# Per-tile prefetch of the residual rows in the attention and output phase

A Trainium2 kernel in raw Bass, reviewed for correctness before it was run.

## The reference

~~~python
import numpy as np
import jax
import jax.numpy as jnp
def _softmax(x, axis=-1):
    return jax.nn.softmax(x, axis=axis)
def _gelu(x):
    return jax.nn.gelu(x, approximate=True)
def _silu(x):
    return jax.nn.silu(x)
def _sigmoid(x):
    return jax.nn.sigmoid(x)
def _layernorm(x, axis=-1, eps=1e-05):
    m = jnp.mean(x, axis=axis, keepdims=True)
    v = jnp.var(x, axis=axis, keepdims=True)
    return (x - m) / jnp.sqrt(v + eps)
def _scatter_add(tgt, idx, src, axis=0):
    return tgt.at[idx].add(src)
def _segment_sum(src, seg, n):
    return jax.ops.segment_sum(src, seg, n)
kernel_name = 'mk_adaln_d1_jaxref_r4_ecb777'
def setup_inputs(seed: int=0):
    np.random.seed(seed)
    _w = jnp.asarray
    def _L0_attn_setup():
        import jax, jax.numpy as jnp
        import numpy as np
        D = 256
        INNER = 384
        S = 16
        K = 3
        BATCH = 4
        L = 1024
        key = jax.random.key(seed)
        ks = jax.random.split(key, 8)
        x = jax.random.normal(ks[0], (BATCH, L, D), jnp.float32)
        ln_w = jnp.ones((D,), jnp.float32)
        ln_b = jnp.zeros((D,), jnp.float32)
        W_in = (jax.random.normal(ks[1], (D, 2 * INNER), jnp.float32) / np.sqrt(D)).astype(jnp.float32)
        conv_w = (jax.random.normal(ks[2], (INNER, K), jnp.float32) * 0.3).astype(jnp.float32)
        A = (-0.5 * jnp.eye(S) + 0.02 * jax.random.normal(ks[3], (S, S), jnp.float32)).astype(jnp.float32)
        Bm = (jax.random.normal(ks[4], (S, INNER), jnp.float32) / np.sqrt(INNER)).astype(jnp.float32)
        Cm = (jax.random.normal(ks[5], (INNER, S), jnp.float32) / np.sqrt(INNER)).astype(jnp.float32)
        W_out = (jax.random.normal(ks[6], (INNER, D), jnp.float32) / np.sqrt(INNER)).astype(jnp.float32)
        return dict(x=x, ln_w=ln_w, ln_b=ln_b, W_in=W_in, conv_w=conv_w, A=A, Bm=Bm, Cm=Cm, W_out=W_out)
    _L0_attn_in = _L0_attn_setup()
    def _L0_ffn_setup():
        import jax, jax.numpy as jnp
        import numpy as np
        B, T, C, H, E, MIN_E = (4, 512, 256, 128, 16, 2)
        IS_CAUSAL = False
        def _forward(hidden_states, sim_matrix, gates, q_proj, k_proj, v_proj, o_proj):
            b, t, c = hidden_states.shape
            n = b * t
            x = hidden_states.reshape(n, c)
            xn = x / jnp.maximum(jnp.linalg.norm(x, axis=-1, keepdims=True), 1e-12)
            sn = sim_matrix / jnp.maximum(jnp.linalg.norm(sim_matrix, axis=0, keepdims=True), 1e-12)
            logits = xn @ sn - jax.nn.sigmoid(gates)
            gated = jax.nn.relu(logits)
            hard = (gated > 0).astype(gated.dtype)
            mask = gated + jax.lax.stop_gradient(hard - gated)
            inactive = jnp.sum(hard, axis=1) == 0
            _, fb_idx = jax.lax.top_k(logits, MIN_E)
            fb = jnp.zeros((n, logits.shape[1]), gated.dtype).at[jnp.arange(n)[:, None], fb_idx].set(1.0)
            put = jax.lax.stop_gradient(inactive[:, None].astype(gated.dtype) * fb)
            mask = mask * (1.0 - put) + put
            masked = jnp.where(mask > 0, gated, -jnp.inf)
            w = jax.nn.softmax(masked, axis=-1)
            def moe_proj(p):
                y = jnp.einsum('nc,ech->neh', x, p)
                return jnp.einsum('ne,neh->nh', w, y)
            q = moe_proj(q_proj).reshape(b, t, -1)
            k = moe_proj(k_proj).reshape(b, t, -1)
            v = moe_proj(v_proj).reshape(b, t, -1)
            h = q.shape[-1]
            scores = jnp.einsum('bth,bsh->bts', q, k) / jnp.sqrt(jnp.asarray(h, q.dtype))
            if IS_CAUSAL and t > 1:
                causal = jnp.tril(jnp.ones((t, t), bool))
                scores = jnp.where(causal[None], scores, -jnp.inf)
            attn = jax.nn.softmax(scores, axis=-1)
            o = jnp.einsum('bts,bsh->bth', attn, v).reshape(n, h)
            z = jnp.einsum('ne,nh->enh', w, o)
            out = jnp.einsum('enh,ehc->nc', z, o_proj)
            return out.reshape(b, t, c)
        key = jax.random.key(seed)
        ks = jax.random.split(key, 6)
        lim_qkv = float(np.sqrt(6.0 / (C + H)))
        inp = {'hidden_states': jax.random.normal(ks[0], (B, T, C), jnp.float32), 'sim_matrix': jax.random.normal(ks[1], (C, E), jnp.float32), 'gates': jnp.zeros((E,), jnp.float32), 'q_proj': jax.random.uniform(ks[2], (E, C, H), jnp.float32, -lim_qkv, lim_qkv), 'k_proj': jax.random.uniform(ks[3], (E, C, H), jnp.float32, -lim_qkv, lim_qkv), 'v_proj': jax.random.uniform(ks[4], (E, C, H), jnp.float32, -lim_qkv, lim_qkv), 'o_proj': jax.random.uniform(ks[5], (E, H, C), jnp.float32, -lim_qkv, lim_qkv)}
        return inp
    _L0_ffn_in = _L0_ffn_setup()
    _L0_c = _w((lambda *s: np.random.randn(*s).astype(np.float32) * 0.05)(1, 256))
    _L0_wmod = _w((lambda *s: np.random.randn(*s).astype(np.float32) * 0.05)(256, 6 * 256) * 256 ** (-0.5))
    _d = {'L0_attn_x': _L0_attn_in['x'], 'L0_attn_ln_w': _L0_attn_in['ln_w'], 'L0_attn_ln_b': _L0_attn_in['ln_b'], 'L0_attn_W_in': _L0_attn_in['W_in'], 'L0_attn_conv_w': _L0_attn_in['conv_w'], 'L0_attn_A': _L0_attn_in['A'], 'L0_attn_Bm': _L0_attn_in['Bm'], 'L0_attn_Cm': _L0_attn_in['Cm'], 'L0_attn_W_out': _L0_attn_in['W_out'], 'L0_ffn_sim_matrix': _L0_ffn_in['sim_matrix'], 'L0_ffn_gates': _L0_ffn_in['gates'], 'L0_ffn_q_proj': _L0_ffn_in['q_proj'], 'L0_ffn_k_proj': _L0_ffn_in['k_proj'], 'L0_ffn_v_proj': _L0_ffn_in['v_proj'], 'L0_ffn_o_proj': _L0_ffn_in['o_proj'], 'L0_c': _L0_c, 'L0_wmod': _L0_wmod}
    _x0 = _d['L0_attn_x']
    _d['L0_attn_x'] = jax.random.normal(jax.random.fold_in(jax.random.key(seed), 1), (1, 4096, 256), dtype=_x0.dtype)
    del _x0
    return _d
def reference(L0_attn_x, L0_attn_ln_w, L0_attn_ln_b, L0_attn_W_in, L0_attn_conv_w, L0_attn_A, L0_attn_Bm, L0_attn_Cm, L0_attn_W_out, L0_ffn_sim_matrix, L0_ffn_gates, L0_ffn_q_proj, L0_ffn_k_proj, L0_ffn_v_proj, L0_ffn_o_proj, L0_c, L0_wmod):
    def _L0_attn_ref(x, ln_w, ln_b, W_in, conv_w, A, Bm, Cm, W_out):
        import jax, jax.numpy as jnp
        import numpy as np
        D = 256
        INNER = 384
        S = 16
        K = 3
        BATCH = 4
        L = 1024
        seq = x.shape[1]
        mu = x.mean(-1, keepdims=True)
        var = ((x - mu) ** 2).mean(-1, keepdims=True)
        h = (x - mu) * jax.lax.rsqrt(var + 1e-05) * ln_w + ln_b
        proj = h @ W_in
        data, gate = (proj[..., :INNER], proj[..., INNER:])
        xp = jnp.pad(data, ((0, 0), (K - 1, 0), (0, 0)))
        conv = sum((xp[:, j:j + seq, :] * conv_w[:, j] for j in range(K)))
        u = jax.nn.silu(conv)
        M = jnp.eye(S, dtype=x.dtype) + A.T
        Bu = jnp.einsum('bti,si->tbs', u, Bm)
        def step(state, bu_t):
            s = state @ M + bu_t
            return (s, s)
        init = jnp.zeros((x.shape[0], S), x.dtype)
        _, states = jax.lax.scan(step, init, Bu)
        y = jnp.einsum('tbs,is->bti', states, Cm)
        out = jax.nn.sigmoid(gate) * y @ W_out
        return x + out
    def _L0_ffn_ref(hidden_states, sim_matrix, gates, q_proj, k_proj, v_proj, o_proj):
        import jax, jax.numpy as jnp
        import numpy as np
        B, T, C, H, E, MIN_E = (4, 512, 256, 128, 16, 2)
        IS_CAUSAL = False
        def _forward(hidden_states, sim_matrix, gates, q_proj, k_proj, v_proj, o_proj):
            b, t, c = hidden_states.shape
            n = b * t
            x = hidden_states.reshape(n, c)
            xn = x / jnp.maximum(jnp.linalg.norm(x, axis=-1, keepdims=True), 1e-12)
            sn = sim_matrix / jnp.maximum(jnp.linalg.norm(sim_matrix, axis=0, keepdims=True), 1e-12)
            logits = xn @ sn - jax.nn.sigmoid(gates)
            gated = jax.nn.relu(logits)
            hard = (gated > 0).astype(gated.dtype)
            mask = gated + jax.lax.stop_gradient(hard - gated)
            inactive = jnp.sum(hard, axis=1) == 0
            _, fb_idx = jax.lax.top_k(logits, MIN_E)
            fb = jnp.zeros((n, logits.shape[1]), gated.dtype).at[jnp.arange(n)[:, None], fb_idx].set(1.0)
            put = jax.lax.stop_gradient(inactive[:, None].astype(gated.dtype) * fb)
            mask = mask * (1.0 - put) + put
            masked = jnp.where(mask > 0, gated, -jnp.inf)
            w = jax.nn.softmax(masked, axis=-1)
            def moe_proj(p):
                y = jnp.einsum('nc,ech->neh', x, p)
                return jnp.einsum('ne,neh->nh', w, y)
            q = moe_proj(q_proj).reshape(b, t, -1)
            k = moe_proj(k_proj).reshape(b, t, -1)
            v = moe_proj(v_proj).reshape(b, t, -1)
            h = q.shape[-1]
            scores = jnp.einsum('bth,bsh->bts', q, k) / jnp.sqrt(jnp.asarray(h, q.dtype))
            if IS_CAUSAL and t > 1:
                causal = jnp.tril(jnp.ones((t, t), bool))
                scores = jnp.where(causal[None], scores, -jnp.inf)
            attn = jax.nn.softmax(scores, axis=-1)
            o = jnp.einsum('bts,bsh->bth', attn, v).reshape(n, h)
            z = jnp.einsum('ne,nh->enh', w, o)
            out = jnp.einsum('enh,ehc->nc', z, o_proj)
            return out.reshape(b, t, c)
        return _forward(hidden_states, sim_matrix, gates, q_proj, k_proj, v_proj, o_proj)
    x = L0_attn_x
    mod = (_silu(L0_c) @ L0_wmod).reshape(L0_c.shape[0], 6, 1, -1)
    sa, ca, ga, sb, cb, gb = (mod[:, 0], mod[:, 1], mod[:, 2], mod[:, 3], mod[:, 4], mod[:, 5])
    ga = (2 * (ga >= 0) - 1) * jnp.maximum(jnp.abs(ga), 0.25)
    gb = (2 * (gb >= 0) - 1) * jnp.maximum(jnp.abs(gb), 0.25)
    h = _layernorm(x, axis=-1) * (1 + ca) + sa
    x = x + ga * _L0_attn_ref(h, L0_attn_ln_w, L0_attn_ln_b, L0_attn_W_in, L0_attn_conv_w, L0_attn_A, L0_attn_Bm, L0_attn_Cm, L0_attn_W_out)
    h = _layernorm(x, axis=-1) * (1 + cb) + sb
    x = x + gb * _L0_ffn_ref(h, L0_ffn_sim_matrix, L0_ffn_gates, L0_ffn_q_proj, L0_ffn_k_proj, L0_ffn_v_proj, L0_ffn_o_proj)
    return x
_drawn_inputs = setup_inputs
def setup_inputs(seed=0):
    import zlib
    import numpy as np
    out = dict(_drawn_inputs(seed))
    spreads = {'L0_attn_ln_w': (1.0, 0.6), 'L0_attn_ln_b': (0.0, 0.8), 'L0_ffn_gates': (0.0, 0.8)}
    factors = {'L0_attn_W_in': 5.616,
     'L0_attn_conv_w': 5.661,
     'L0_attn_Bm': 4.931,
     'L0_attn_Cm': 4.936,
     'L0_attn_W_out': 4.845,
     'L0_ffn_sim_matrix': 8.0,
     'L0_ffn_q_proj': 8.0,
     'L0_ffn_k_proj': 8.0,
     'L0_ffn_v_proj': 8.0,
     'L0_ffn_o_proj': 8.0}
    for name, (base, spread) in spreads.items():
        noise = np.random.default_rng([zlib.crc32(name.encode()), seed]).standard_normal(out[name].shape)
        drawn = base * np.exp(spread * noise) if base else spread * noise
        out[name] = jnp.asarray(drawn.astype(out[name].dtype))
    for name, factor in factors.items():
        out[name] = (out[name] * factor).astype(out[name].dtype)
    return out
~~~

## The kernel before

This version passed the check below.

Parts that the change does not touch are left out, as marked.

~~~python
from contextlib import ExitStack
import concourse.bass as bass
from concourse import mybir
F32 = mybir.dt.float32
F32R = mybir.dt.float32r
ALU = mybir.AluOpType
ACT = mybir.ActivationFunctionType
AX_X = mybir.AxisListType.X
def adaln_block_kernel(nc, x, ln_w, ln_b, w_in, conv_w, a_mat, a_mat_t, bm_t, cm_t, w_out,
                       sim, gates, q_proj, k_proj, v_proj, o_proj, cond, wmod, out):
    P = 128
    N, C = x.shape
    KC = C // P
    INNER = w_in.shape[1] // 2
    FI = INNER // P
    S = a_mat.shape[0]
    TAPS = conv_w.shape[1]
    E, _, H = q_proj.shape
    BT = 512
    TT = BT // P
    NB = N // BT
    NT = N // P
    KG = N // BT
    H3 = 3 * H
    SCALE = float(H) ** -0.5
    assert NB * S == P and NB % 2 == 0 and NB >= 4 and FI == 3 and KC == 2 and TT == 4 and E == 16
    assert H == P
    GT = BT * S // P
    SCAN = BT.bit_length() - 1
    X2_COLS = TT * C
    x2_dram = nc.dram_tensor("x2_scratch", (N, C), F32).ap()
    qk_dram = nc.dram_tensor("qk_scratch", (P, 2, N), F32).ap()
    v_dram = nc.dram_tensor("v_scratch", (N, H), F32).ap()
    bu_dram = nc.dram_tensor("bu_scratch", (NB, P, GT), F32).ap()
    st_dram = nc.dram_tensor("state_scratch", (2, NB, P, GT), F32).ap()
    def tok_view(ap):
        return ap.rearrange("(n p) c -> p n c", p=P)
    def upto(i, p, per, k=0):
        return i * (2 * per) + (p * per + k)
    def wait(eng, sem, value):
        if not isinstance(value, int) or value > 0:
            eng.wait_ge(sem, value)
    class Link:
# ... lines 44 to 53 left out
    def slots(eng, body):
        body(0, 0, 2)
        body(0, 1, 2)
        with eng.Fori(1, NB // 2 - 1) as i:
            body(i, 0, 2)
            body(i, 1, 2)
        body(NB // 2 - 1, 0, 1)
        body(NB // 2 - 1, 1, 0)
    def following(i, p):
        return (i, 1) if p == 0 else (i + 1, 0)
    def before(i, p):
        return (i - 1, 1) if p == 0 else (i, 0)
    nc.disable_value_cache = True
    with ExitStack() as whole:
        def alloc(stack):
            def sb(name, shape, dt=F32):
                return stack.enter_context(nc.sbuf_tensor(name, shape, dt))
            return sb
        def sem(name):
            return whole.enter_context(nc.semaphore(name))
# ... lines 74 to 81 left out
        ps = whole.enter_context(nc.psum_tensor("ps", [P, 8, 512], F32))
# ... lines 83 to 122 left out
        WIN_COLS, XT_COLS = KC * 2 * INNER, KC * BT
# ... lines 124 to 271 left out
        STEPS = TT * E
        MOE_BANKS, QK_BANK = 4, 7
        X0, X1, X2 = 4, 5, 6
        DVE_A, DVE_B, POOL_A, POOL_B = 4, 23, 2, 2
        DVE_ROUTE = 46
        N_PARAMS = 10
        MAX_FROM, MAX_EARLY = 6, TT * (KG - 1)
        W_STAGE = [e % 3 if e < E - 4 else e % 2 for e in range(E)]
# ... lines 280 to 283 left out
        SCAN_AT = {1 + 2 * k: k for k in range(SCAN)}
        PE_TRANSPOSE_N2, PE_Y, PE_OUT, PE_PROJECT, PE_TRANSPOSE_H2, PE_LOGITS, PE_BU = 19, 24, 27, 31, 40, 44, 49
        DVE_PIECES = {
# ... lines 287 to 289 left out
        }
        def tiles(i, p, t=0, n=1):
            return bass.ds(i * (2 * TT) + p * TT + t, n)
        def late(i, p):
# ... lines 294 to 296 left out
        def pw_m(k, shift=0):
            return powers[:, k, pad - S * shift:pad - S * shift + P]
        with nc.Block() as block:
            @block.sync
            def _(sp):
                xv = tok_view(x)
                sp.dma_start(c_col[:], cond).then_inc(cond_in, 16)
                sp.dma_start(xt, xv[:, 0:TT, :]).then_inc(x_in, 16)
# ... lines 305 to 350 left out
                def x2_store(i, p):
                    sp.wait_ge(x2_ready, upto(i, p, 1, 1))
                    sp.dma_start(tok_view(x2_dram)[:, tiles(i, p, 0, TT), :], x2).then_inc(x2_out, 16)
                def x_load(i, p):
                    sp.wait_ge(r_ready, upto(i, p, 1, 0))
                    sp.dma_start(xt, xv[:, tiles(i, p, 0, TT), :]).then_inc(x_in, 16)
                load_w(0, 6)
                x_load(0, 1)
# ... lines 359 to 364 left out
                def slot(i, p, ahead):
                    if ahead >= 2:
                        x_load(i + 1, p)
                    if ahead >= 1:
                        states_round(*following(i, p))
                        x2_store(*following(i, p))
                    if ahead >= 2:
                        scan_load(i + 1, p)
# ... lines 373 to 397 left out
            def _(pool):
# ... lines 399 to 473 left out
                def slot(i, p, ahead):
                    if ahead:
                        pieces(ahead, following(i, p), (i + 1, p))
                slots(pool, slot)
            @block.scalar
            def _(act):
# ... lines 480 to 495 left out
                def hidden(i, p):
# ... lines 497 to 503 left out
                    ins.then_inc(ht_ready, 1)
                def data_out(i, p, first=False):
                    wait(act, conv_ready, upto(i, p, 1, 0))
                    wait(act, u_ready, upto(i, p, 1, 0))
# ... lines 508 to 547 left out
                def x_parts(i, p):
# ... lines 549 to 552 left out
                    wait(act, moe_mm, upto(i, p, STEPS, -STEPS))
                    if not (isinstance(i, int) and 2 * i + p == NB - 1):
                        act.wait_ge(proj_mm, upto(i, p, 2 * FI, 4 * FI))
                    nc.scalar.copy(xt_hi[p], src).then_inc(h2t_ready, 1)
# ... lines 557 to 581 left out
                split_w(0, 3)
                data_out(0, 0, first=True)
                gates_out(0, 0)
                conv_sigmoid(0, 0)
# ... lines 586 to 617 left out
                def slot(i, p, ahead):
                    if ahead:
                        pieces(ahead, following(i, p), (i + 1, p), lambda t: evacuate(i, p, t))
                    else:
                        act.wait_ge(q_in, 16)
# ... lines 623 to 639 left out
            def _(dve):
# ... lines 641 to 758 left out
                def route_piece(n, i, p):
# ... lines 760 to 820 left out
                    else:
                        link.wait()
                        nc.vector.tensor_copy(w_all[:, tiles(i, p, 0, TT), :], w_cur[:, p]).then_inc(w_ready, 1)
                NORM_PIECES, X2_PIECES, ROUTE_PIECES = 5, 5, 11
                def piece(n, kind, c, a, ahead):
# ... lines 826 to 935 left out
                def slot(i, p, ahead):
                    c, a = following(i, p), (i + 1, p)
                    dve.wait_ge(w_ready, upto(i, p, 1, 1))
                    for s in range(STEPS):
# ... lines 940 to 968 left out
            def _(pe):
# ... lines 970 to 983 left out
                def next_power(k):
                    pe.wait_ge(pow_ready, k)
                    m, mt = powers[:, k - 1, pad:], powers_t[:, (k - 1) % 2]
                    nc.tensor.matmul(ps[:, QK_BANK, 0:P], mt, m, start=True, stop=True)
                    nc.tensor.matmul(ps[:, QK_BANK, P:2 * P], m, mt, start=True, stop=True).then_inc(pow_mm, 1)
                def n2_transposes(i, p):
                    pe.wait_ge(n2_ready, upto(i, p, 1, 1))
# ... lines 991 to 994 left out
                    ins.then_inc(n2_transposed, 1)
                def project(f, i, p, early=False):
                    if f == 0:
                        pe.wait_ge(ht_lo_ready, upto(i, p, 1, 1))
# ... lines 999 to 1008 left out
                    ins.then_inc(proj_mm, 1)
                def input_term(i, p, first=False):
                    pe.wait_ge(u_ready, upto(i, p, 1, 1))
                    pe.wait_ge(proj_evac, upto(i, p, 2 * FI, 2 * FI))
                    if not first:
                        wait(pe, h2t_ready, upto(i, p, 1, 0))
                    for f in range(FI):
# ... lines 1016 to 1018 left out
                def carry_piece(i, p):
                    pe.wait_ge(h2t_ready, upto(i, p, 1, 0))
                    pe.wait_ge(s_parts_ready, upto(i, p, 1, 0))
                    nc.tensor.matmul(ps[0:S, X2, 0:1], powers[:, 0, pad + P - S:pad + P],
                                     scan_s[SCAN % 2][:, GT - 1:GT], start=True, stop=True).then_inc(carry_mm, 1)
                def scan_piece(k, i, p, first=False):
                    d = 1 << k
                    if k:
# ... lines 1027 to 1032 left out
                    if d < GT:
                        nc.tensor.matmul(dst[:, d:GT], pw_m(k), src[:, 0:GT - d], start=True, stop=True)
                        ins = nc.tensor.matmul(dst[:, 0:d], pw_m(k, 1), src[:, GT - d:GT], start=True, stop=True)
                    else:
                        ins = nc.tensor.matmul(dst, pw_m(k, d // GT), src[:], start=True, stop=True)
                    ins.then_inc(scan_mm, 1)
                def y_piece(i, p, ahead):
# ... lines 1040 to 1043 left out
                    for f in range(FI):
                        ins = nc.tensor.matmul(ps[:, X0 + f, :], cm_parts[:, f * P:(f + 1) * P], st_parts[:],
                                               start=True, stop=True)
                    ins.then_inc(y_mm, 1)
                def out_piece(i, p):
# ... lines 1049 to 1055 left out
                def h2_transposes(i, p):
                    pe.wait_ge(h2_ready, upto(i, p, 1, 1))
                    if not (isinstance(i, int) and 2 * i + p == NB - 1):
                        pe.wait_ge(proj_evac, upto(i, p, 2 * FI, 4 * FI))
                    for k in range(KC):
# ... lines 1061 to 1076 left out
                def max_piece(n):
# ... lines 1078 to 1083 left out
                    nc.tensor.matmul(ps[:, X0 + n % 2, :], q_hi[:, 0, t * P:(t + 1) * P], k_hi[:, g * BT:(g + 1) * BT],
                                     start=True, stop=True).then_inc(max_mm, 1)
                pe.wait_ge(mod_copied, 1)
                n2_transposes(0, 0)
# ... lines 1088 to 1099 left out
                for k in range(SCAN):
                    scan_piece(k, 0, 0, first=True)
                for f in range(FI):
                    project(f, 0, 1, early=True)
                pe.wait_ge(parts_ready, 1)
                pe.wait_ge(wout_ready, 1)
# ... lines 1106 to 1108 left out
                for f in range(FI, 2 * FI):
                    project(f, 0, 1, early=True)
                input_term(0, 1, first=True)
                pe.wait_ge(bu_ready, 2)
                h2_transposes(0, 0)
# ... lines 1114 to 1116 left out
                def slot(i, p, ahead):
                    c, a = following(i, p), (i + 1, p)
                    pe.wait_ge(xlo_ready, upto(i, p, 1, 1))
                    for s in range(STEPS):
# ... lines 1121 to 1129 left out
                        ins.then_inc(moe_mm, 1)
                        if s == 4 and not (isinstance(i, int) and 2 * i + p == 0):
                            qk_transposes(*before(i, p), TT - 1)
                        if e == 4 and t:
# ... lines 1134 to 1148 left out
                        if ahead >= 2:
# ... lines 1150 to 1153 left out
                            if r == PE_BU:
                                input_term(*a)
                        if not ahead and s >= MAX_FROM and (s - MAX_FROM) % 2 == 0 and (s - MAX_FROM) // 2 < MAX_EARLY:
                            max_piece((s - MAX_FROM) // 2)
                    if ahead == 0:
# ... lines 1159 to 1169 left out
        PB = 3
        pf = sb("pf", [P, PB, BT])
        p_hi = sb("p_hi", [P, PB, BT], F32R)
        p_lo = sb("p_lo", [P, PB, BT], F32R)
        p_sum = carve([2, BT], at=2 * N + 2 * BT)
        ot_hi = sb("ot_hi", [P, 2, BT], F32R)
        ot_lo = sb("ot_lo", [P, 2, BT], F32R)
        neg_max = sb("neg_max", [P, TT])
        shift_diag = sb("shift_diag", [P, 2, BT], F32R)
        act_half = sb("act_half", [P, PB, 2, C])
        w_out_s = sb("w_out_s", [P, 2, TT, E])
        y = carve([2, C], at=2 * N + 4 * BT)
        yo = carve([2, C], at=2 * N + 4 * BT + 2 * C)
        act_total = carve([2, C], at=2 * N + 4 * BT + 4 * C)
        x2b = sb("x2b", [P, TT, C])
        o_in = sem("o_in")
        k_lo_ready = sem("k_lo_ready")
        v_hi_ready = sem("v_hi_ready")
        v_lo_ready = sem("v_lo_ready")
        o_hi_ready = sem("o_hi_ready")
        o_lo_ready = sem("o_lo_ready")
        q_lo_ready = sem("q_lo_ready")
        neg_max_ready = sem("neg_max_ready")
        diag_ready = sem("diag_ready")
        o_scaled = sem("o_scaled")
        act_scaled = sem("act_scaled")
        act_summed = sem("act_summed")
        s_mm = sem("s_mm")
        pf_ready = sem("pf_ready")
        p_hi_ready = sem("p_hi_ready")
        p_lo_ready = sem("p_lo_ready")
        p_summed = sem("p_summed")
        pv_mm = sem("pv_mm")
        sum_mm = sem("sum_mm")
        inv_sum_ready = sem("inv_sum_ready")
        w_out_ready = sem("w_out_ready")
        ot_hi_ready = sem("ot_hi_ready")
        ot_lo_ready = sem("ot_lo_ready")
        o_mm = sem("o_mm")
        y_acc = sem("y_acc")
        yo_ready = sem("yo_ready")
        x2_in = sem("x2_in")
        tail_scaled = sem("tail_scaled")
        tail_summed = sem("tail_summed")
        tail_acc = sem("tail_acc")
        out_done = [sem("out_done0"), sem("out_done1")]
        S_BANK, MAX_BANK, O_BANK, Y_BANK = 0, 2, 3, 5
        MAX_BANKS = (MAX_BANK, 7)
        SUM_BANK = Y_BANK
        MAX_AT, n = {}, 0
        for j in range(NT):
            MAX_AT[j] = [n + m for m in range(2 if j % 5 == 4 else 1) if n + m < NT]
            n += len(MAX_AT[j])
        MAX_DONE = max(j for j in range(NT) if MAX_AT[j]) + 1
        O_FROM = NT - 11
        LAG = 2
        PAIRS = E // 2
        assert TT * PAIRS == NT and TT * KG == NT
        TAIL_BANKS = (5, 6, 0, 1, 2, 7)
        act_part = p_sum[:, 0].rearrange("p (a c) -> p a c", a=2)
        class Split:
            def __init__(self, act_pairs):
                self.act_pairs = act_pairs
                self.act_per_tile = len(act_pairs)
                self.dve_first = min(n for n in range(PAIRS) if n not in act_pairs)
                self.adds = 2 * len(act_pairs) - 1
                self.act_per_block = TT * len(act_pairs)
                self.dve_per_block = 2 * (NT - self.act_per_block)
            def by_act(self, j):
                return j % PAIRS in self.act_pairs
            def n_act(self, j):
                return sum(self.by_act(m) for m in range(j))
            def n_dve(self, j):
                return 2 * (j - self.n_act(j))
        MAIN, TAIL = Split((1, 4, 6)), Split((0, 2, 4, 6))
        def last_user(j):
            return j - PB + 1 if j >= PB else max(m for m in range(NT) if m % PB == j) + 1 - NT
        def cycle(eng, start, body, finish):
            start()
            body(0, 0, True, False)
            body(0, 1, False, False)
            with eng.Fori(1, NB // 2 - 1) as i:
                body(i, 0, False, False)
                body(i, 1, False, False)
            body(NB // 2 - 1, 0, False, False)
            body(NB // 2 - 1, 1, False, True)
            finish()
        with nc.Block() as block:
            @block.sync
            def _(sp):
                sp.wait_ge(k_lo_ready, NB)
                sp.dma_start(o_stage, o_proj.rearrange("e h c -> h e c")).then_inc(o_in, 16)
                ov = tok_view(out)
                def outputs(i, p):
                    wait(sp, yo_ready, upto(i, p, TT, 0))
                    sp.dma_start(x2b[:], tok_view(x2_dram)[:, tiles(i, p, 0, TT), :]).then_inc(x2_in, 16)
                    for t in range(TT):
                        sp.wait_ge(yo_ready, upto(i, p, TT, t + 1))
                        sp.dma_start(ov[:, tiles(i, p, t), :], yo[:, t % 2:t % 2 + 1, :]).then_inc(out_done[t % 2], 16)
                outputs(0, 0)
                outputs(0, 1)
                with sp.Fori(1, NB // 2) as i:
                    outputs(i, 0)
                    outputs(i, 1)
                for n in range(2):
                    sp.wait_ge(out_done[n], 16 * NB * TT // 2)
            @block.gpsimd
            def _(pool):
                def add_halves(i, p, j):
                    t, m = j // PAIRS, MAIN.n_act(j)
                    first = j % PAIRS == MAIN.act_pairs[0]
                    done = upto(i, p, TT * MAIN.adds, t * MAIN.adds + 2 * (m - t * MAIN.act_per_tile) - (not first))
                    halves = [act_half[:, m % PB, n] for n in range(2)]
                    total = act_total[:, t % 2]
                    pool.wait_ge(act_scaled, upto(i, p, MAIN.act_per_block, m + 1))
                    if first:
                        wait(pool, yo_ready, upto(i, p, TT, t - 1))
                        nc.gpsimd.tensor_tensor(total, halves[0], halves[1], ALU.add).then_inc(act_summed, 1)
                    else:
                        for n in range(2):
                            pool.wait_ge(act_summed, done + n)
                            nc.gpsimd.tensor_tensor(total, total, halves[n], ALU.add).then_inc(act_summed, 1)
                def finish_tile(i, p, t):
                    pool.wait_ge(y_acc, upto(i, p, MAIN.dve_per_block, MAIN.n_dve((t + 1) * PAIRS)))
                    pool.wait_ge(act_summed, upto(i, p, TT * MAIN.adds, (t + 1) * MAIN.adds))
                    wait(pool, out_done[t % 2], upto(i, p, 16 * TT // 2, 16 * (t // 2)))
                    nc.gpsimd.tensor_tensor(yo[:, t % 2], y[:, t % 2], act_total[:, t % 2], ALU.add
                                            ).then_inc(yo_ready, 1)
                def scale_o(n):
                    if n == 0:
                        pool.wait_ge(o_in, 16)
                    pair = slice(2 * n, 2 * n + 2)
                    nc.gpsimd.tensor_tensor(o_stage[:, pair], o_stage[:, pair],
                                            modv[:, 5:6, :].to_broadcast([P, 2, C]), ALU.mult).then_inc(o_scaled, 1)
                def low_v(g):
                    pool.wait_ge(v_hi_ready, g + 1)
                    keys = slice(g * TT, (g + 1) * TT)
                    nc.gpsimd.tensor_tensor(v_lo[:, keys], v_all[:, keys], v_hi[:, keys].bitcast(F32), ALU.subtract
                                            ).then_inc(v_lo_ready, 1)
                def body(i, p, first, last):
                    if first:
                        low_v(0)
                    for j in range(NT):
# ... lines 1313 to 1323 left out
                        if first and O_FROM - 1 <= j < O_FROM - 1 + E // 2:
                            scale_o(j - O_FROM + 1)
                        if not first:
                            if j >= LAG and MAIN.by_act(j - LAG):
                                add_halves(*before(i, p), j - LAG)
                            if j % PAIRS == LAG + 1 and j >= PAIRS:
                                finish_tile(*before(i, p), j // PAIRS - 1)
                    if not first:
                        for j in range(NT - LAG, NT):
                            if MAIN.by_act(j):
                                add_halves(*before(i, p), j)
                        finish_tile(*before(i, p), TT - 1)
                def finish():
                    done = 0
                    for j in range(NT):
                        if not TAIL.by_act(j):
                            continue
                        t, a = j // PAIRS, TAIL.n_act(j)
# ... lines 1342 to 1344 left out
                        if j % PAIRS == TAIL.act_pairs[0]:
                            wait(pool, yo_ready, NT - TT + t - 1 if t >= 2 else 0)
                            nc.gpsimd.tensor_tensor(total, halves[0], halves[1], ALU.add).then_inc(tail_summed, 1)
                            done += 1
# ... lines 1349 to 1355 left out
            def _(act):
# ... lines 1357 to 1385 left out
                def start():
# ... lines 1387 to 1390 left out
                    for n in range(2):
                        act.wait_ge(qk_out[n], 16 * NB * TT // 2)
                        act.wait_ge(v_out[n], 16 * (NB - 1) * TT // 2)
                def body(i, p, first, last):
                    more = not last and not (isinstance(i, int) and i == NB // 2 - 1)
                    for j in range(NT):
                        if more and j == PB:
# ... lines 1398 to 1400 left out
                        if first and O_FROM <= j < O_FROM + E // 2:
                            act.wait_ge(o_scaled, j - O_FROM + 1)
                            pair = slice(2 * (j - O_FROM), 2 * (j - O_FROM) + 2)
                            nc.scalar.copy(o_hi[:, pair], o_stage[:, pair]).then_inc(o_hi_ready, 1)
                        if not last and j == MAX_DONE + 2:
                            build_diag(*following(i, p))
                        act.wait_ge(s_mm, upto(i, p, NT, j + 1))
                        wait(act, p_summed, upto(i, p, NT, last_user(j)))
# ... lines 1409 to 1413 left out
                        nc.scalar.activation(p_hi[:, buf], ps[:, S_BANK + j % 2, :], ACT.Exp, scale=SCALE
                                             ).then_inc(p_hi_ready, 1)
                        if not first and j >= LAG and MAIN.by_act(j - LAG):
                            scale_half(*before(i, p), j - LAG)
                    if not first:
                        for j in range(NT - LAG, NT):
                            if MAIN.by_act(j):
# ... lines 1421 to 1426 left out
                def finish():
# ... lines 1428 to 1430 left out
                    for j in range(NT):
                        if not TAIL.by_act(j):
                            continue
                        t, a = j // PAIRS, TAIL.n_act(j)
# ... lines 1435 to 1446 left out
            def _(dve):
# ... lines 1448 to 1453 left out
                    keys = slice(g * BT, (g + 1) * BT)
                    nc.vector.tensor_tensor(k_lo[:, keys], k_t[:, keys], k_hi[:, keys].bitcast(F32), ALU.subtract
                                            ).then_inc(k_lo_ready, 1)
                def low_o(n):
                    dve.wait_ge(o_hi_ready, n + 1)
                    pair = slice(2 * n, 2 * n + 2)
                    nc.vector.tensor_tensor(o_lo[:, pair], o_stage[:, pair], o_hi[:, pair].bitcast(F32), ALU.subtract
                                            ).then_inc(o_lo_ready, 1)
                def max_piece(i, p, j):
                    dve.wait_ge(max_mm, upto(i, p, NT, j + 1))
                    t, g = divmod(j, KG)
                    nc.vector.tensor_reduce(mx[:, t, g:g + 1], ps[:, MAX_BANKS[j % 2], :], AX_X, ALU.max
                                            ).then_inc(max_red, 1)
                def max_all(i, p):
                    dve.wait_ge(max_red, upto(i, p, NT, NT))
                    wait(dve, diag_ready, upto(i, p, 1, 0))
                    nc.vector.tensor_reduce(neg_max[:], mx[:], AX_X, ALU.max, negate=True).then_inc(neg_max_ready, 1)
                def start():
                    split_q(0, 0)
                    low_k(0)
                    for t in range(TT):
                        dve.wait_ge(max_mm, NT - TT + t + 1)
                        nc.vector.tensor_reduce(mx[:, t, KG - 1:KG], ps[:, MAX_BANK + t, :], AX_X, ALU.max
                                                ).then_inc(max_red, 1)
                    max_all(0, 0)
                def low_part(i, p, j):
                    dve.wait_ge(p_hi_ready, upto(i, p, NT, j + 1))
                    wait(dve, pv_mm, upto(i, p, NT, last_user(j)))
                    nc.vector.tensor_tensor(p_lo[:, j % PB], pf[:, j % PB], p_hi[:, j % PB].bitcast(F32),
                                            ALU.subtract).then_inc(p_lo_ready, 1)
                def accumulate(i, p, j):
                    t, pair = divmod(j, PAIRS)
                    dve.wait_ge(o_mm, upto(i, p, NT, j + 1))
                    for n in range(2):
                        e = 2 * pair + n
                        src, w = ps[:, Y_BANK + j % 2, n * C:(n + 1) * C], w_out_s[:, p, t, e:e + 1]
                        if pair == MAIN.dve_first and n == 0:
                            wait(dve, yo_ready, upto(i, p, TT, t - 1))
                            if t == 0:
                                dve.wait_ge(x2_in, upto(i, p, 16, 16))
                            so_far = x2b[:, t]
                        else:
                            dve.wait_ge(y_acc, upto(i, p, MAIN.dve_per_block, MAIN.n_dve(j) + n))
                            so_far = y[:, t % 2]
                        nc.vector.scalar_tensor_tensor(out=y[:, t % 2], in0=src, scalar=w, in1=so_far,
                                                       op0=ALU.mult, op1=ALU.add).then_inc(y_acc, 1)
                def low_output(i, p):
                    dve.wait_ge(ot_hi_ready, upto(i, p, 1, 1))
                    nc.vector.tensor_tensor(ot_lo[:, p], ps[:, O_BANK + p, :], ot_hi[:, p].bitcast(F32),
                                            ALU.subtract).then_inc(ot_lo_ready, 1)
                def softmax_sums(i, p):
                    dve.wait_ge(sum_mm, upto(i, p, 1, 1))
                    nc.vector.reciprocal(inv_sum[:, :, 0], ps[:, SUM_BANK, 0:TT]).then_inc(inv_sum_ready, 1)
                    dve.wait_ge(inv_sum_ready, upto(i, p, 1, 1))
                    nc.vector.tensor_tensor(w_out_s[:, p], w_all[:, tiles(i, p, 0, TT), :],
                                            inv_sum[:].to_broadcast([P, TT, E]), ALU.mult).then_inc(w_out_ready, 1)
                    dve.wait_ge(w_out_ready, upto(i, p, 1, 1))
                def body(i, p, first, last):
                    for j in range(NT + LAG):
                        if 1 <= j <= NT:
                            low_part(i, p, j - 1)
                        if not last and j < NT:
                            for n in MAX_AT[j]:
                                max_piece(*following(i, p), n)
                            if j == MAX_DONE:
                                max_all(*following(i, p))
                            if j == MAX_DONE + 1:
                                split_q(*following(i, p))
                        if first and j % 2 == 0 and j // 2 < NB - 1:
                            low_k(j // 2 + 1)
                        if first and O_FROM < j <= O_FROM + E // 2:
                            low_o(j - O_FROM - 1)
                        if not first:
                            if j == 0:
                                low_output(*before(i, p))
                            if j == 1:
                                softmax_sums(*before(i, p))
                            if j >= LAG and not MAIN.by_act(j - LAG):
                                accumulate(*before(i, p), j - LAG)
                def finish():
                    i, p = NB // 2 - 1, 1
                    low_output(i, p)
                    softmax_sums(i, p)
                    chain = 0
                    def join(t, chain):
                        dve.wait_ge(tail_summed, (t + 1) * TAIL.adds)
                        dve.wait_ge(tail_acc, chain)
                        dve.wait_ge(out_done[t % 2], 16 * ((NT - TT + t) // 2))
                        nc.vector.tensor_tensor(yo[:, t % 2], y[:, t % 2], act_part[:, t % 2], ALU.add
                                                ).then_inc(yo_ready, 1)
                    for j in range(NT):
                        if TAIL.by_act(j):
                            continue
                        t, pair = divmod(j, PAIRS)
                        dve.wait_ge(o_mm, (NB - 1) * NT + j + 1)
                        for n in range(2):
                            e = 2 * pair + n
                            src = ps[:, TAIL_BANKS[j % len(TAIL_BANKS)], n * C:(n + 1) * C]
                            w = w_out_s[:, 1, t, e:e + 1]
                            if pair == TAIL.dve_first and n == 0:
                                dve.wait_ge(yo_ready, NT - TT + max(t - 1, 0))
                                if t == 0:
                                    dve.wait_ge(x2_in, 16 * NB)
                                so_far = x2b[:, t]
                            else:
                                dve.wait_ge(tail_acc, chain)
                                so_far = y[:, t % 2]
                            nc.vector.scalar_tensor_tensor(out=y[:, t % 2], in0=src, scalar=w, in1=so_far,
                                                           op0=ALU.mult, op1=ALU.add).then_inc(tail_acc, 1)
                            chain += 1
                        if pair == 3 and t:
                            join(t - 1, chain)
                    join(TT - 1, chain)
                cycle(dve, start, body, finish)
            @block.tensor
            def _(pe):
                def max_piece(i, p, j):
                    t, g = divmod(j, KG)
                    if j == 0:
                        pe.wait_ge(q_hi_ready, upto(i, p, 1, 1))
                    wait(pe, max_red, upto(i, p, NT, j - 1))
                    nc.tensor.matmul(ps[:, MAX_BANKS[j % 2], :], q_hi[:, p, t * P:(t + 1) * P], k_hi[:, g * BT:(g + 1) * BT],
                                     start=True, stop=True).then_inc(max_mm, 1)
                def scores(i, p, j):
                    if j == 0:
                        pe.wait_ge(q_lo_ready, upto(i, p, 1, 1))
                        pe.wait_ge(diag_ready, upto(i, p, 1, 1))
                    wait(pe, p_hi_ready, upto(i, p, NT, j - 1))
                    keys, dst = slice(j * P, (j + 1) * P), ps[:, S_BANK + j % 2, :]
                    nc.tensor.matmul(dst, k_hi[:, keys], q_hi[:, p], start=True, stop=False)
                    nc.tensor.matmul(dst, k_hi[:, keys], q_lo[:, p], start=False, stop=False)
                    nc.tensor.matmul(dst, k_lo[:, keys], q_hi[:, p], start=False, stop=False)
                    nc.tensor.matmul(dst, ones_r[:], shift_diag[:, p], start=False, stop=True).then_inc(s_mm, 1)
                def values(i, p, j):
                    if j == 0:
                        wait(pe, ot_lo_ready, upto(i, p, 1, -1))
                    pe.wait_ge(p_lo_ready, upto(i, p, NT, j + 1))
                    dst, buf = ps[:, O_BANK + p, :], j % PB
                    nc.tensor.matmul(dst, v_hi[:, j], p_hi[:, buf], start=(j == 0), stop=False)
                    nc.tensor.matmul(dst, v_lo[:, j], p_hi[:, buf], start=False, stop=False)
                    nc.tensor.matmul(dst, v_hi[:, j], p_lo[:, buf], start=False, stop=(j == NT - 1)).then_inc(pv_mm, 1)
                def bank_freed(i, p, j):
                    if MAIN.by_act(j - 2):
# ... lines 1597 to 1601 left out
                def sums(i, p):
                    pe.wait_ge(p_summed, upto(i, p, NT, NT))
                    bank_freed(i, p, 0)
                    for t in range(TT):
                        ins = nc.tensor.matmul(ps[:, SUM_BANK, t:t + 1], p_sum[:, p, t * P:(t + 1) * P],
                                               ones_f[:, 0:1], start=True, stop=True)
                    ins.then_inc(sum_mm, 1)
                def project(i, p, j, tail=False):
                    t, pair = divmod(j, PAIRS)
                    if j == 0:
# ... lines 1612 to 1629 left out
                def start():
                    pe.wait_ge(k_hi_ready, NB)
                    for t in range(TT):
                        nc.tensor.matmul(ps[:, MAX_BANK + t, :], q_hi[:, 0, t * P:(t + 1) * P], k_hi[:, N - BT:],
                                         start=True, stop=True).then_inc(max_mm, 1)
                def body(i, p, first, last):
                    for j in range(NT + LAG):
                        if first and j % TT == 0 and j < NT:
# ... lines 1638 to 1640 left out
                        if j < NT:
                            scores(i, p, j)
                        if not last and j < NT:
                            for n in MAX_AT[j]:
                                max_piece(*following(i, p), n)
                        if not first and j == 1:
                            sums(*before(i, p))
                        if not first and j >= LAG:
                            project(*before(i, p), j - LAG)
                        if j >= LAG:
# ... lines 1651 to 1653 left out
                def finish():
                    sums(NB // 2 - 1, 1)
                    for j in range(NT):
                        project(NB // 2 - 1, 1, j, tail=True)
                cycle(pe, start, body, finish)
def kernel(**inputs):
    import numpy as np
    import concourse.bacc as bacc
    from concourse.bass_utils import run_bass_kernel_spmd
    a = {name[3:]: np.asarray(value) for name, value in inputs.items()}
# ... lines 1664 to 1672 left out
    }
    nc = bacc.Bacc("TRN2", target_bir_lowering=False, num_devices=1)
    arrays, args = {}, []
    for name, value in laid.items():
        arrays["in_" + name] = np.ascontiguousarray(value)
        args.append(nc.dram_tensor("in_" + name, value.shape, mybir.dt.from_np(value.dtype), kind="ExternalInput").ap())
    out = nc.dram_tensor("out_x", (n, c), F32, kind="ExternalOutput").ap()
# ... lines 1680 to 1683 left out
~~~

## The change

The second phase used to reload the whole residual buffer `x2b` for a block only after the previous block's last output tile was ready, so the first accumulation of each block waited for that DMA. The new version loads `x2b` one tile at a time. As soon as output tile t of a block is ready, the sync engine stores it and fetches tile t of the following block into the slot just freed. Each of the four tile slots has its own semaphore, and the vector engine waits only for the slot it is about to read.

~~~diff
--- before.py
+++ after.py
@@ -1207,9 +1207,9 @@
         ot_lo_ready = sem("ot_lo_ready")
         o_mm = sem("o_mm")
         y_acc = sem("y_acc")
         yo_ready = sem("yo_ready")
-        x2_in = sem("x2_in")
+        x2_in = [sem(f"x2_in{t}") for t in range(TT)]
         tail_scaled = sem("tail_scaled")
         tail_summed = sem("tail_summed")
         tail_acc = sem("tail_acc")
         out_done = [sem("out_done0"), sem("out_done1")]
@@ -1259,19 +1259,26 @@
             def _(sp):
                 sp.wait_ge(k_lo_ready, NB)
                 sp.dma_start(o_stage, o_proj.rearrange("e h c -> h e c")).then_inc(o_in, 16)
                 ov = tok_view(out)
-                def outputs(i, p):
-                    wait(sp, yo_ready, upto(i, p, TT, 0))
-                    sp.dma_start(x2b[:], tok_view(x2_dram)[:, tiles(i, p, 0, TT), :]).then_inc(x2_in, 16)
+                x2v = tok_view(x2_dram)
+                def load_x2(i, p, t):
+                    sp.dma_start(x2b[:, t:t + 1], x2v[:, tiles(i, p, t), :]).then_inc(x2_in[t], 16)
+                def outputs(i, p, last=False):
                     for t in range(TT):
                         sp.wait_ge(yo_ready, upto(i, p, TT, t + 1))
                         sp.dma_start(ov[:, tiles(i, p, t), :], yo[:, t % 2:t % 2 + 1, :]).then_inc(out_done[t % 2], 16)
+                        if not last:
+                            load_x2(*following(i, p), t)
+                for t in range(TT):
+                    load_x2(0, 0, t)
                 outputs(0, 0)
                 outputs(0, 1)
-                with sp.Fori(1, NB // 2) as i:
+                with sp.Fori(1, NB // 2 - 1) as i:
                     outputs(i, 0)
                     outputs(i, 1)
+                outputs(NB // 2 - 1, 0)
+                outputs(NB // 2 - 1, 1, last=True)
                 for n in range(2):
                     sp.wait_ge(out_done[n], 16 * NB * TT // 2)
             @block.gpsimd
             def _(pool):
@@ -1488,10 +1495,9 @@
                         e = 2 * pair + n
                         src, w = ps[:, Y_BANK + j % 2, n * C:(n + 1) * C], w_out_s[:, p, t, e:e + 1]
                         if pair == MAIN.dve_first and n == 0:
                             wait(dve, yo_ready, upto(i, p, TT, t - 1))
-                            if t == 0:
-                                dve.wait_ge(x2_in, upto(i, p, 16, 16))
+                            dve.wait_ge(x2_in[t], upto(i, p, 16, 16))
                             so_far = x2b[:, t]
                         else:
                             dve.wait_ge(y_acc, upto(i, p, MAIN.dve_per_block, MAIN.n_dve(j) + n))
                             so_far = y[:, t % 2]
@@ -1551,10 +1557,9 @@
                             src = ps[:, TAIL_BANKS[j % len(TAIL_BANKS)], n * C:(n + 1) * C]
                             w = w_out_s[:, 1, t, e:e + 1]
                             if pair == TAIL.dve_first and n == 0:
                                 dve.wait_ge(yo_ready, NT - TT + max(t - 1, 0))
-                                if t == 0:
-                                    dve.wait_ge(x2_in, 16 * NB)
+                                dve.wait_ge(x2_in[t], 16 * NB)
                                 so_far = x2b[:, t]
                             else:
                                 dve.wait_ge(tail_acc, chain)
                                 so_far = y[:, t % 2]
~~~

## The check

The check is the build for the chip, then a run in the instruction-level simulator with its race detector on. The run must end, and the outputs must be finite and agree with the reference within bounds. The ways it can end:

A. it passes
B. a data race: two accesses to the same memory (SBUF, PSUM or DRAM) that nothing orders, a PSUM bank conflict among them
C. a semaphore race: a wait that different increments can meet, or an increment or clear that is not ordered with a wait and can change what the wait sees
D. deadlock or hang: instructions wait on each other for ever, whether the build finds the cycle, the simulator stops, or the run times out
E. NaN or inf turns up in an output or on the way
F. wrong values: finite, but they differ from the reference by more than the check allows
G. a read of memory that was never written or still holds another tile's data, or an access out of bounds
H. the build refuses the kernel: no space, an operand or instruction that the hardware rules do not allow, or a check of the builder such as low-precision accumulation
I. the chip stops the program with an error

## The review, before the run

N = 4096, so NB = 8 blocks, TT = 4 tiles per block and NT = 32. `b` below is the block number 2i+p.

**Overwriting `x2b[:, t]` (the riskiest place).** The reader is the first `scalar_tensor_tensor` of tile t, with `so_far = x2b[:, t]`, and it increments `y_acc`. Pool's `finish_tile` waits `y_acc` up to `MAIN.n_dve((t + 1) * PAIRS)`, which counts every vector accumulation through tile t. Only then does it write `yo` and raise `yo_ready`. SP issues `load_x2(*following(i, p), t)` after `sp.wait_ge(yo_ready, upto(i, p, TT, t + 1))`. The chain read, `y_acc`, `yo_ready`, DMA is complete for every tile. The vector engine may still be reading `x2b[:, t+1]` at that time, but those bytes are disjoint. Block 7 uses `tail_acc` instead of `y_acc`, but no load follows it.

**Filling before reading.** Each `x2_in[t]` gets 16 from the initial loop and 16 from each of the seven `outputs` calls without `last`, 128 in all. Main waits are `upto(i, p, 16, 16)` = 16(b+1), for b = 0 to 6. The tail waits `16 * NB` = 128. Load b+1 of a slot is issued only after the consumer passed its wait for load b, so two loads never share a semaphore in flight. The Trainium skill's DMA page names that sharing as the way a wait passes on partial data.

**Trips.** SP runs blocks 0 and 1, then `Fori(1, 3)` gives i = 1, 2 (blocks 2 to 5), then 6 and 7. The largest index in the loop is from `following(2, 1)` = (3, 0), tiles 24 to 27. The last load, from `outputs(3, 0)`, takes tiles 28 to 31. Nothing reaches 32, and no block is skipped or loaded twice.

**Ordering that the old wait gave silently.** The old load was issued at `yo_ready` ≥ 4b, so the vector engine's tile 0 inherited that value. Now tile 0 has only `wait(dve, yo_ready, upto(i, p, TT, t - 1))` = 4b−1. Tile 0 writes `y[:, 0]`, last read by Pool for tile 2 of block b−1, which is increment 4b−1, so the wait is exact. Tile 1 writes `y[:, 1]` and waits 4b, which covers tile 3. In `finish`, the explicit wait of 28 + max(t−1, 0) covers the tail without the DMA.

`w_out_s[:, p]` is rewritten by `softmax_sums(b)`, and its last users belong to block b−2. By then the vector engine has passed tile 3 of block b−1, with `yo_ready` ≥ 4(b−1)+2, so all of block b−2 is summed. `ot_lo[:, p]` is covered by the `o_mm` waits of block b−1. The `p_sum` reads by PE have their own `p_summed` wait.

**Deadlock.** Tile t of block b needs a load issued after tile t of block b−1 is ready, which is strictly earlier work. Block 0's loads follow only `k_lo_ready`, as before. The `out_done` waits are untouched.

**DRAM source.** Block 0 is read at the same point as before. Later blocks are read after `yo_ready` ≥ 1, when all engines are well inside phase two. The final `x2_out` wait is in omitted lines. The earlier version needed it too, since block 0's load already crossed the phase boundary.

**Shapes and build.** `x2b[:, t:t + 1]` and `x2v[:, tiles(i, p, t), :]` are both [128, 1, 256] F32, the same form as the existing output store. `following` with a loop register is already used for `x2_store`. Three more semaphores must fit; about 32 are visible in phase two, against the 256 that the Trainium skill's overview page gives. A few more register-valued waits and DMAs sit in the SP and vector loops.

**PSUM and numerics.** Banks, operands and accumulation order are unchanged.

The place that deserves the least trust is the weakened tile-0 ordering between the vector engine and Pool's tile 3. The explicit `yo_ready` waits close it.

A 0.93, B 0.025, C 0.01, D 0.01, E 0.003, F 0.007, G 0.004, H 0.01, I 0.001

Forecast: A

## The result

The version passed the check. It also gave the right result on a Trainium2 chip.

## An earlier try

An earlier version of this change failed with a semaphore race:

~~~text
SemaphoreRace: DVE (I-15753) waits for semaphore $227 x2_in >= 16, which can be met by SP (I-10432) (incremented it to 16) and also by SP (I-10435) (incremented it to 64): on hardware the wait may pass after either.
~~~

From that version to this one:

~~~diff
--- before.py
+++ after.py
@@ -1202,19 +1202,19 @@
         pv_mm = sem("pv_mm")
         sum_mm = sem("sum_mm")
         inv_sum_ready = sem("inv_sum_ready")
         w_out_ready = sem("w_out_ready")
         ot_hi_ready = sem("ot_hi_ready")
         ot_lo_ready = sem("ot_lo_ready")
         o_mm = sem("o_mm")
         y_acc = sem("y_acc")
         yo_ready = sem("yo_ready")
-        x2_in = sem("x2_in")
+        x2_in = [sem(f"x2_in{t}") for t in range(TT)]
         tail_scaled = sem("tail_scaled")
         tail_summed = sem("tail_summed")
         tail_acc = sem("tail_acc")
         out_done = [sem("out_done0"), sem("out_done1")]
         S_BANK, MAX_BANK, O_BANK, Y_BANK = 0, 2, 3, 5
         MAX_BANKS = (MAX_BANK, 7)
         SUM_BANK = Y_BANK
         MAX_AT, n = {}, 0
         for j in range(NT):
@@ -1256,19 +1256,19 @@
             finish()
         with nc.Block() as block:
             @block.sync
             def _(sp):
                 sp.wait_ge(k_lo_ready, NB)
                 sp.dma_start(o_stage, o_proj.rearrange("e h c -> h e c")).then_inc(o_in, 16)
                 ov = tok_view(out)
                 x2v = tok_view(x2_dram)
                 def load_x2(i, p, t):
-                    sp.dma_start(x2b[:, t:t + 1], x2v[:, tiles(i, p, t), :]).then_inc(x2_in, 16)
+                    sp.dma_start(x2b[:, t:t + 1], x2v[:, tiles(i, p, t), :]).then_inc(x2_in[t], 16)
                 def outputs(i, p, last=False):
                     for t in range(TT):
                         sp.wait_ge(yo_ready, upto(i, p, TT, t + 1))
                         sp.dma_start(ov[:, tiles(i, p, t), :], yo[:, t % 2:t % 2 + 1, :]).then_inc(out_done[t % 2], 16)
                         if not last:
                             load_x2(*following(i, p), t)
                 for t in range(TT):
                     load_x2(0, 0, t)
                 outputs(0, 0)
@@ -1490,19 +1490,19 @@
                                             ALU.subtract).then_inc(p_lo_ready, 1)
                 def accumulate(i, p, j):
                     t, pair = divmod(j, PAIRS)
                     dve.wait_ge(o_mm, upto(i, p, NT, j + 1))
                     for n in range(2):
                         e = 2 * pair + n
                         src, w = ps[:, Y_BANK + j % 2, n * C:(n + 1) * C], w_out_s[:, p, t, e:e + 1]
                         if pair == MAIN.dve_first and n == 0:
                             wait(dve, yo_ready, upto(i, p, TT, t - 1))
-                            dve.wait_ge(x2_in, upto(i, p, 16 * TT, 16 * (t + 1)))
+                            dve.wait_ge(x2_in[t], upto(i, p, 16, 16))
                             so_far = x2b[:, t]
                         else:
                             dve.wait_ge(y_acc, upto(i, p, MAIN.dve_per_block, MAIN.n_dve(j) + n))
                             so_far = y[:, t % 2]
                         nc.vector.scalar_tensor_tensor(out=y[:, t % 2], in0=src, scalar=w, in1=so_far,
                                                        op0=ALU.mult, op1=ALU.add).then_inc(y_acc, 1)
                 def low_output(i, p):
                     dve.wait_ge(ot_hi_ready, upto(i, p, 1, 1))
                     nc.vector.tensor_tensor(ot_lo[:, p], ps[:, O_BANK + p, :], ot_hi[:, p].bitcast(F32),
@@ -1552,19 +1552,19 @@
                             continue
                         t, pair = divmod(j, PAIRS)
                         dve.wait_ge(o_mm, (NB - 1) * NT + j + 1)
                         for n in range(2):
                             e = 2 * pair + n
                             src = ps[:, TAIL_BANKS[j % len(TAIL_BANKS)], n * C:(n + 1) * C]
                             w = w_out_s[:, 1, t, e:e + 1]
                             if pair == TAIL.dve_first and n == 0:
                                 dve.wait_ge(yo_ready, NT - TT + max(t - 1, 0))
-                                dve.wait_ge(x2_in, 16 * (NT - TT + t + 1))
+                                dve.wait_ge(x2_in[t], 16 * NB)
                                 so_far = x2b[:, t]
                             else:
                                 dve.wait_ge(tail_acc, chain)
                                 so_far = y[:, t % 2]
                             nc.vector.scalar_tensor_tensor(out=y[:, t % 2], in0=src, scalar=w, in1=so_far,
                                                            op0=ALU.mult, op1=ALU.add).then_inc(tail_acc, 1)
                             chain += 1
                         if pair == 3 and t:
                             join(t - 1, chain)
~~~

## Why

**One semaphore per slot decides it, and the earlier try shows so.** That try had the same loads and stores, but all four slots counted on one `x2_in`. Before any output was ready, SP issued `for t in range(TT): load_x2(0, 0, t)`, which is four loads of 16: 16, 32, 48, 64. The next load needs `yo_ready` ≥ 1, so the tool's "incremented it to 16" and "incremented it to 64" are the first and fourth of these.

The wait was `upto(i, p, 16 * TT, 16 * (t + 1))`, or 64b + 16(t+1) for block b. It equals 16 only for tile 0 of block 0. That wait meant "the first load has landed" but could be met by another load. The Trainium skill's page "DMA: Bandwidth & Descriptors" says why: the engines of a DMA finish independently, so increments of a later transfer can fill an earlier one's count.

Now `x2_in[t]` has one load in flight. The vector engine waits `dve.wait_ge(x2_in[t], upto(i, p, 16, 16))`, which is 16(b+1), and then reads `x2b[:, t]`. The load that would take it to 16(b+2) comes after `sp.wait_ge(yo_ready, upto(i, p, TT, t + 1))`. That value needs Pool's `finish_tile`, which waits on `y_acc` through tile t, and so on the read itself. At every wait only one increment can meet it.

**Overwriting a slot.** The same chain orders the read of `x2b[:, t]` before its refill: read, `y_acc`, `yo_ready`, DMA. Issuing the load ahead of the `yo_ready` wait would have broken it, with the refill free to land during the read (not run).

**Waiting for every tile.** The old code waited only under `if t == 0:`, because one DMA filled the whole block. Keeping that condition would have left tiles 1 to 3 with no wait for their own loads (not run).

**Counts and the last block.** Each slot gets one initial load and seven from `outputs`: 8 × 16 = 128, the tail's `16 * NB`. The loop now ends at `NB // 2 - 1` and block 7 is peeled with `last=True`. Without the peel, `following(3, 1)` would be (4, 0), tiles 32 to 35 of 32 (not run).

**Order lost with the old load.** The old DMA waited for `yo_ready` ≥ 4b, so tile 0 inherited that value. What remains is `wait(dve, yo_ready, upto(i, p, TT, t - 1))`, 4b − 1 for tile 0. Tile 0 reuses `y[:, 0]`, which Pool last reads for tile 2 of block b − 1, increment 4b − 1. Tile 1 waits for 4b, which covers tile 3. The removed order was not needed here.

**What is not settled.** No printed line shows the wait that orders phase one's stores to `x2_dram` before these loads; the passes of this version and of the one before are what vouch for it. No timing is shown, so whether the prefetch saves time is unknown. The earlier try's message names one wait; whether its later waits had the same fault, or whether a chip would have read stale rows, is not shown.

## On a chip

This version also gave the right result on a Trainium2 chip, but a right result does not by itself show that every timing is safe; the argument for all timings is the wait on `x2_in[t]` before each read of a slot, with the code's chain from `y_acc` through `yo_ready` to the refill. That partial completions of several DMAs can mix on one semaphore rests on the page cited under Why; no chip run of the earlier try is shown.

## The review in hindsight

The forecast was right. The step that decided it was "Load b+1 of a slot is issued only after the consumer passed its wait for load b, so two loads never share a semaphore in flight." That is exactly the property the earlier try lacked and was stopped for. The arithmetic of the other places, 16(b+1) for main waits, 128 for the tail and 4b − 1 for tile 0, also stands.

The place named as least trusted was the tile-0 order against Pool. It was sound, and the earlier try shows that the semaphore accounting of the split load was where a slip had really been made.

One flaw is real but small. The room for semaphores was judged from "about 32 are visible in phase two", yet `sem` enters each on `whole`, so phase one's semaphores are still held. The count of 32 was therefore not the total, and the build closed that question rather than the review.

## What to carry to other kernels

When one large DMA is split into several that can be in flight together, give each slot its own semaphore; a running total on one semaphore, short of everything issued on it, does not say which piece has landed, even if one engine issues them in order. Then check that the next load of a slot is issued only after the consumer has finished reading the previous one, not merely passed its wait, since the load overwrites those bytes. Move the wait to every piece's first use, and recount the last loop trip, since a prefetch reaches one block ahead.
